# A change to a kernel

A Trainium2 kernel in raw Bass. Each change is traced through the code before it is run; then its result is given, and at the end why.

## The inputs

From the reference program:

~~~python
kernel_name = 'mk_early_fusion_d2_tok_img1024_r4_685913'
~~~

The reference program's inputs, by name, type and shape:

~~~text
x: float32 [16, 3, 96, 96]
txt: float32 [16, 128, 256]
L0_tok_cls_token: float32 [1, 1, 256]
L0_tok_cls_pos_embedding: float32 [1, 1, 256]
L0_tok_ln1_g: float32 [768]
L0_tok_ln1_b: float32 [768]
L0_tok_W: float32 [768, 256]
L0_tok_bias: float32 [256]
L0_tok_ln2_g: float32 [256]
L0_tok_ln2_b: float32 [256]
L0_attn_W_in: float32 [256, 560]
L0_attn_b_in: float32 [560]
L0_attn_A_log: float32 [16]
L0_attn_W_out: float32 [256, 256]
L0_attn_b_out: float32 [256]
L0_ffn_macro_w: float32 [256, 4]
L0_ffn_micro_w: float32 [4, 256, 2]
L0_ffn_gate_w: float32 [8, 256, 512]
L0_ffn_up_w: float32 [8, 256, 512]
L0_ffn_down_w: float32 [8, 512, 256]
L1_attn_Wq: float32 [256, 256]
L1_attn_bq: float32 [256]
L1_attn_Wk: float32 [256, 256]
L1_attn_bk: float32 [256]
L1_attn_Wv: float32 [256, 256]
L1_attn_bv: float32 [256]
L1_attn_Wf: float32 [256, 256]
L1_attn_bf: float32 [256]
L1_ffn_w1: float32 [4, 256, 1024]
L1_ffn_b1: float32 [4, 1024]
L1_ffn_w2: float32 [4, 1024, 256]
L1_ffn_b2: float32 [4, 256]
L1_ffn_wr: float32 [256, 4]
L1_ffn_br: float32 [4]
~~~

## The kernel

This version passes the check below. Parts that the changes do not touch are left out, as marked.

~~~python
from contextlib import ExitStack
import numpy as np
import concourse.bass as bass
from concourse import mybir
F32 = mybir.dt.float32
BF16 = mybir.dt.bfloat16
F16 = mybir.dt.float16
I32 = mybir.dt.int32
U32 = mybir.dt.uint32
ALU = mybir.AluOpType
ACT = mybir.ActivationFunctionType
AX = mybir.AxisListType.X
AXS = [mybir.AxisListType.X, mybir.AxisListType.XY]
P = 128
BATCH, TEXT, D = 16, 128, 256
GRID, PATCH, CH = 6, 16, 3
IMG = GRID * GRID + 1
SEQ = IMG + TEXT
PDIM = PATCH * PATCH * CH
PC = PDIM // P
KC = D // P
PER = 3
IT = -(-BATCH // PER)
IROWS = PER * IMG
IPAD = 112
LAST = BATCH - PER * (IT - 1)
NT = BATCH + IT
PB = IT * PER
NS = 16
SG = 3
SB = PB // SG
EPS = 1e-5
G0, E0, F0 = 4, 2, 512
SLOT0 = (BATCH * SEQ + G0 * (P - 1)) // P
W0N = 2 * KC * F0 + (F0 // P) * D
E1, F1, TOPK = 4, 1024, 2
SLOT1 = (TOPK * BATCH * SEQ + E1 * (P - 1)) // P
HF = F1 // F0
W1N = KC * F1 + (F1 // P) * D
W1W = E1 * W1N
PAY0 = D + E0
PAY1 = D + E1
TOKENS = NT * P
DUMP = 2 * TOKENS
RUNS = [(0, 6, P), (6, 6, P), (12, 4, P), (BATCH, IT - 1, IROWS), (NT - 1, 1, LAST * IMG)]
CW = 1024
NFULL = -(-BATCH * SEQ // P)
NCST = 3 * P + NT + 4 * NT + 4 * NFULL + SLOT1 + NT + TOPK * NT + 3
NCOL = 22
NWS = KC * (96 + D + D + 12)
XW0 = G0 * E0 * W0N
STOP = 5
# ... lines 53 to 59 stand in the diff
    return n + n % 2
class Region:
    def __init__(self, t, words, at=0):
        self.t, self.words, self.at = t, words, at
    def take(self, shape, dt=F32):
        n = int(np.prod(shape))
        words = n if dt not in (BF16, F16) else ceil_even(n) // 2
        assert self.at + words <= self.words, (self.at, words, self.words)
        ap = self.t[:, self.at:self.at + words]
        self.at += ceil_even(words)
        if dt != F32:
            ap = ap.bitcast(dt)
        if len(shape) == 1:
            return ap
        names = "abcdef"[:len(shape)]
        kw = {c: s for c, s in zip(names[1:], shape[1:])}
        return ap.rearrange(f"p ({' '.join(names)}) -> p {' '.join(names)}", **kw)
class Chain:
    def __init__(self, eng, sem):
        self.eng, self.sem, self.n, self.loop = eng, sem, 0, None
    def link(self, ins):
        ins.then_inc(self.sem, 1)
        if self.loop is None:
            self.n += 1
            self.eng.wait_ge(self.sem, self.n)
        else:
            self.loop[1] += 1
            self.eng.wait_ge(self.sem, self.loop[0] * self.loop[2] + (self.n + self.loop[1]))
    def begin(self, i, per):
        self.loop = [i, 0, per]
    def end(self, trips):
        assert self.loop[1] == self.loop[2], self.loop
        self.n += trips * self.loop[2]
        self.loop = None
C_BANKS = (7, 0)
Y_BANKS = (6, 7, 0)
def tile_rows(t):
    return P if t < BATCH else IROWS if t < NT - 1 else LAST * IMG
def token_tiles(eng, body, pair_of=None):
    with eng.Fori(0, BATCH // 2) as i:
        if pair_of is not None:
            pair_of[0] = i
        body(2 * i, P, 0)
        body(2 * i + 1, P, 1)
    with eng.Fori(0, (IT - 2) // 2) as j:
        body(BATCH + 2 * j, IROWS, 0)
        body(BATCH + 1 + 2 * j, IROWS, 1)
    body(NT - 2, IROWS, 0)
    body(NT - 1, LAST * IMG, 1)
def pipelined(eng, n, body):
    pairs = (n - 3) // 2
    body(0, 0, 0)
    body(1, 1, 0)
    with eng.Fori(1, 1 + pairs) as j:
        body(2 * j, 0, j)
        body(2 * j + 1, 1, j)
    for i in range(2 + 2 * pairs, n):
        body(i, i % 2, i // 2)
def known(i, value):
    return isinstance(i, int) and i == value
def batch_cols(view, t, rows):
    if rows == P:
        return view[:, :, bass.ds(t * SEQ + IMG, TEXT)]
    nb = rows // IMG
    part = view[:, :, bass.ds((t - BATCH) * (PER * SEQ), PER * SEQ)]
    return part.rearrange("p k (b s) -> p k b s", s=SEQ)[:, :, 0:nb, 0:IMG]
def wait_from(eng, sem, value):
    if isinstance(value, int) and value <= 0:
        return
    eng.wait_ge(sem, value)
def build(nc, txt, patches, wtok, cols, rows_a, consts, pe_table, wsmall, w0, wattn, rows_f, w1, wsmall1,
          b1rows, b2rows, out, stop=99):
    with ExitStack() as ctx:
        def sb(name, shape, dt=F32):
            return ctx.enter_context(nc.sbuf_tensor(name, shape, dt))
        def sem(name):
            return ctx.enter_context(nc.semaphore(name))
        h = sb("h", [P, NT, D])
        XW, YW = G0 * E0 * W0N, 16900
        X = sb("X", [P, XW])
        Y = sb("Y", [P, YW])
        stage = sb("stage", [P, 2, CW])
# ... lines 142 to 196 left out
        pt = ry.take([IT, PDIM])
# ... lines 198 to 203 left out
        rows = ry.take([6, D])
        r_g2, r_b2, r_tb, r_cls, r_cpos, r_bout = (rows[:, i, :] for i in range(6))
# ... lines 206 to 227 left out
        end = Region(X, XW, XW - (NSM1 + 2 * (F1 // P) * E1 + 2 * E1 * D))
# ... lines 229 to 236 left out
        XE = XW - (NSM1 + 2 * (F1 // P) * E1 + 2 * E1 * D)
        rx = Region(X, XE)
        wq, wk, wv, wf = (rx.take([KC, D]) for _ in range(4))
        tab = X[:, 4 * KC * D:NATT]
        k_cos, k_sin, k_nsin = (tab[:, i * SEQ:(i + 1) * SEQ] for i in range(3))
        k_maskA, k_maskB = tab[:, 3 * SEQ:3 * SEQ + P], tab[:, 3 * SEQ + P:4 * SEQ + P]
        rx.at = ceil_even(NATT)
        rowsF = rx.take([2, D])
        xnF = rx.take([2, D])
        xTi = rx.take([KC, PB * IMG])
        xTb = rx.take([2, KC, SEQ])
        qkT = rx.take([2, 2, KC, SEQ])
        qT, kT = qkT[:, :, 0], qkT[:, :, 1]
        tcos = rx.take([2, KC, SEQ])
        tsin = rx.take([2, KC, SEQ])
        vb = rx.take([2, 2, D])
        sA1, sB1 = rx.take([P]), rx.take([SEQ])
        pA, pB = rx.take([P]), rx.take([SEQ])
        pT1, pT2 = rx.take([SEQ]), rx.take([SEQ - P])
        oTb = rx.take([KC, P])
        oTi = rx.take([KC, PB * IMG])
        nmax, smax, psum_, rsum = (rx.take([2]) for _ in range(4))
        rg = Region(X, XE)
        b1b = rg.take([E1 * F1])
        early = Region(X, XE, rg.at)
        inrow1, intile1 = early.take([TOPK * NT, P], BF16), early.take([TOPK * NT, 3, SLOT1], BF16)
        back1 = rg.take([NT, D])
        mid1 = rg.take([2, F0])
        assert early.at <= rg.at
        pay1 = rg.take([NT, PAY1])
        back0 = pay1.rearrange("p t n -> p (t n)")[:, 0:NT * D].rearrange("p (t n) -> p t n", t=NT)
        wall1 = rg.take([SLOT1])
        x2G = rg.take([2, KC, P])
        x1in = rg.take([2, PAY1])
        y1buf = rg.take([2, D])
        x1h, x1l = rg.take([2, KC, P], F16), rg.take([2, KC, P], F16)
        hh1 = rg.take([2, F0])
        h1Th, h1Tl = rg.take([2, 4, P], F16), rg.take([2, 4, P], F16)
        csum = rg.take([D])
        w1h = Y[:, 0:W1W // 2].bitcast(F16)
        w1l = Y[:, W1W // 2:W1W].bitcast(F16)
        w0h = X[:, 0:XW // 2].bitcast(F16)
        w0l = X[:, XW // 2:XW].bitcast(F16)
        text_loaded = sem("text_loaded")
        patches_loaded = sem("patches_loaded")
        small_loaded = sem("small_loaded")
        consts_ready = sem("consts_ready")
        pads_zeroed = sem("pads_zeroed")
        dve_done = sem("dve_done")
        act_done = sem("act_done")
        var_ready = sem("var_ready")
        std_ready = sem("std_ready")
        nega_ready = sem("nega_ready")
        patch_normed = sem("patch_normed")
        patch_tr = sem("patch_tr")
        patch_copied = sem("patch_copied")
        tokb_psum = sem("tokb_psum")
        wt_scaled = sem("wt_scaled")
        tok_psum = sem("tok_psum")
        tok_added = sem("tok_added")
        tok_ready = sem("tok_ready")
        xn_ready = sem("xn_ready")
        xn_tr = sem("xn_tr")
        xT_copied = sem("xT_copied")
        bcd_psum = sem("bcd_psum")
        bc_copied = sem("bc_copied")
        dl_copied = sem("dl_copied")
        abs_ready = sem("abs_ready")
        sp_ready = sem("sp_ready")
        delta_ready = sem("delta_ready")
        decay_ready = sem("decay_ready")
        sc_ready = sem("sc_ready")
        y_psum = sem("y_psum")
        z_psum = sem("z_psum")
        g_ready = sem("g_ready")
        o_psum = sem("o_psum")
        h_added = sem("h_added")
        hb_added = sem("hb_added")
# ... lines 315 to 320 stand in the diff
        logits_ready = sem("logits_ready")
        sig_ready = sem("sig_ready")
        choice_ready = sem("choice_ready")
        count_psum = sem("count_psum")
        pay_ready = sem("pay_ready")
        x_in = [sem("x_in0"), sem("x_in1")]
        x_tr = sem("x_tr")
        x_w = sem("x_w")
        x_hi = sem("x_hi")
        x_lo = sem("x_lo")
        gate_psum = sem("gate_psum")
        up_psum = sem("up_psum")
        act_out = sem("act_out")
        h_ready = sem("h_ready")
        hT_psum = sem("hT_psum")
        hT_hi = sem("hT_hi")
        hT_lo = sem("hT_lo")
        y_done = sem("y_done")
        y_copied = sem("y_copied")
        y_out = [sem("y_out0"), sem("y_out1")]
        hot_ready = sem("hot_ready")
        map_psum = sem("map_psum")
        source_ready = sem("source_ready")
        dest_ready = sem("dest_ready")
        rows_stored = sem("rows_stored")
        taken_back = [sem(f"taken_back{i}") for i in range(len(RUNS))]
        added_back = sem("added_back")
        out_written = sem("out_written")
        slots_ready = sem("slots_ready")
        amax_ready = sem("amax_ready")
        amax_row = sem("amax_row")
        amax_all = sem("amax_all")
        amax_psum = sem("amax_psum")
        scale_ready = sem("scale_ready")
        attn_loaded = sem("attn_loaded")
        xTi_copied = sem("xTi_copied")
        xTb_copied = sem("xTb_copied")
        xTb_image = sem("xTb_image")
        q_psum = sem("q_psum")
        k_psum = sem("k_psum")
        v_psum = sem("v_psum")
        rope_mul = sem("rope_mul")
        rope_done = sem("rope_done")
        v_copied = sem("v_copied")
        s_psum = sem("s_psum")
        s_max = sem("s_max")
        p_exp = sem("p_exp")
        p_normed = sem("p_normed")
        pt_psum = sem("pt_psum")
        pt_copied = sem("pt_copied")
        ot_psum = sem("ot_psum")
        ot_copied = sem("ot_copied")
        pr_psum = sem("pr_psum")
        bf_added = sem("bf_added")
        h3_added = sem("h3_added")
        experts1_loaded = sem("experts1_loaded")
        small1_loaded = sem("small1_loaded")
        gb_ready = sem("gb_ready")
        gb_split = sem("gb_split")
        c_psum = sem("c_psum")
        biased = sem("biased")
        y_based = sem("y_based")
        NSMALL = 6
        class Layer0:
            scale, unscale = hscale[:, 0:1], hscale[:, 1:2]
            tiles, before, experts = SLOT0, 0, G0
            rows_in, rows_out = xs0, ys0
            wh, wl, per_expert = w0h, w0l, E0 * W0N
            x, y, xhi, xlo, mid, act_, hi, lo = xin, ybuf, xh, xl, sg, hh, hTh, hTl
            def w_in(e, k, up):
                return e * W0N + (up * KC + k) * F0
            def w_out(e, c):
                return e * W0N + 2 * KC * F0 + c * D
            ups, y_banks = 2, (6, 6)
        class Layer1:
            scale, unscale = hscale[:, 2:3], hscale[:, 3:4]
            tiles, before, experts = SLOT1, SLOT0, E1
            rows_in, rows_out = xs1, ys1
            wh, wl, per_expert = w1h, w1l, W1N
            x, y, xhi, xlo, mid, act_, hi, lo = x1in, y1buf, x1h, x1l, mid1, hh1, h1Th, h1Tl
# ... lines 401 to 406 left out
        def dump(sp):
# ... lines 408 to 413 left out
            if stop == 4:
                sp.wait_ge(h3_added, NT)
                sp.wait_ge(stage_free, AHEAD + XW // CW + W1W // CW)
            n = store_out(sp)
            sp.wait_ge(out_written, 16 * n)
        def store_out(sp, n=0):
            for k, (t, tiles, r) in enumerate(RUNS):
# ... lines 421 to 427 left out
                for b in range(PER * (t - BATCH), min(BATCH, PER * (t - BATCH + tiles))):
                    first = (b % PER) * IMG
                    sp.dma_start(out[b, 0:IMG, :], h[first:first + IMG, BATCH + b // PER, :]).then_inc(out_written, 16)
# ... lines 431 to 578 left out
        def ffn_pe(pe, L):
# ... lines 580 to 601 left out
            def product_out(i, s, base, slot):
# ... lines 603 to 605 left out
                for c in range(4):
                    off = base + L.w_out(s, c)
                    for n, (h_, w_) in enumerate(((L.hi, L.wh), (L.hi, L.wl), (L.lo, L.wh))):
# ... lines 609 to 638 left out
        def ffn_act(act, L):
# ... lines 640 to 650 left out
            def split_h(i, s):
                act.wait_ge(hT_psum, 2 * (L.before + i) + s + 1)
                nc.scalar.activation(L.hi[:, s, :, :].rearrange("p c r -> p (c r)"), PS[:, 4 + s, 0:F0], ACT.Copy,
# ... lines 654 to 716 left out
        def ffn_dve(dve, L):
# ... lines 718 to 739 left out
            def split_h(i, s):
                dve.wait_ge(hT_hi, 2 * (L.before + i) + s + 1)
                nc.vector.scalar_tensor_tensor(out=L.lo[:, s, :, :].rearrange("p c r -> p (c r)"), in0=PS[:, 4 + s, 0:F0],
                                               scalar=L.scale, in1=L.hi[:, s, :, :].rearrange("p c r -> p (c r)"),
# ... lines 744 to 799 left out
        def pe_rest(pe):
# ... lines 801 to 804 left out
            pe.wait_ge(stage_free, AHEAD + XW // CW)
# ... lines 806 to 818 left out
        def dve_rest(dve, chain, inverse_roots):
# ... lines 820 to 822 left out
            dve.wait_ge(stage_free, AHEAD + XW // CW)
            gate_up = w0h.rearrange("p (e n) -> p e n", e=G0 * E0)[:, :, 0:2 * KC * F0]
# ... lines 825 to 865 left out
        def sp_attention(sp):
# ... lines 867 to 871 left out
            first = XW // CW
            sp.wait_ge(added_back, len(RUNS))
            with sp.Fori(0, W1W // CW // 2) as n:
                for k in range(2):
                    sp.wait_ge(stage_free, first + 2 * n + (k + 1))
                    sp.dma_start(stage[:, k, :], w1[:, bass.ds((2 * n + k) * CW, CW)]).then_inc(stage_full[k], 16)
        def heads(eng, body):
            body(0, 0)
            body(1, 1)
            with eng.Fori(1, BATCH // 2 - 1) as j:
# ... lines 882 to 885 left out
        def pe_attention(pe):
            pe.wait_ge(attn_loaded, 32)
            for n in range(IT):
# ... lines 889 to 894 left out
            def text(b, slot):
                pe.wait_ge(xn_ready, NF + IT + b + 1)
                if known(b, 0):
                    pe.wait_ge(xTi_copied, IT)
# ... lines 899 to 948 left out
            project(0, 0)
            def batch(b, slot):
                scores(b, slot)
                if not known(b, BATCH - 1):
                    project(b + 1, 1 - slot)
                transpose_p(b, slot)
                if not known(b, 0):
                    out_text(b - 1, 1 - slot)
                if not (isinstance(b, int) and b >= BATCH - 2):
                    text(b + 2, slot)
                values(b, slot)
            heads(pe, batch)
            out_text(BATCH - 1, 1)
            for n in range(IT):
                r = tile_rows(BATCH + n)
                if n == 0:
                    pe.wait_ge(h3_added, BATCH)
                for m in range(KC):
                    ins = nc.tensor.matmul(PS[0:r, 6 - n, 0:D], oTi[:, m, n * IROWS:n * IROWS + r], wf[:, m, :],
                                           start=(m == 0), stop=(m == KC - 1))
                ins.then_inc(pr_psum, 1)
        def act_attention(act, roots):
            roots(5)
            for n in range(IT):
                act.wait_ge(xn_tr, AHEAD + NF + n + 1)
                nc.scalar.activation(xTi[:, :, n * IROWS:(n + 1) * IROWS],
                                     PS[:, 7, 0:KC * P].rearrange("p (k r) -> p k r", k=KC)[:, :, 0:IROWS],
                                     ACT.Copy).then_inc(xTi_copied, 1)
            def text(b, slot):
                act.wait_ge(xn_tr, AHEAD + NF + IT + b + 1)
                nc.scalar.activation(xTb[:, slot, :, IMG:SEQ], PS[:, 7, 0:KC * P].rearrange("p (k r) -> p k r", k=KC),
                                     ACT.Copy).then_inc(xTb_copied, 1)
            def exps(b):
                act.wait_ge(s_max, b + 1)
                nc.scalar.activation(pA, sA1, ACT.Exp, bias=nmax[:, 0:1], scale=SCALE, accum_out=psum_[:, 0:1])
                nc.scalar.activation(pB[0:SEQ - P, :], sB1[0:SEQ - P, :], ACT.Exp, bias=nmax[0:SEQ - P, 1:2], scale=SCALE,
                                     accum_out=psum_[0:SEQ - P, 1:2]).then_inc(p_exp, 1)
            def copy_pt(b):
                act.wait_ge(pt_psum, b + 1)
                nc.scalar.activation(pT1, PS[:, 4, 0:SEQ], ACT.Copy)
                nc.scalar.activation(pT2[0:SEQ - P, :], PS[0:SEQ - P, 4, SEQ:2 * SEQ - P], ACT.Copy).then_inc(pt_copied, 1)
            def copy_ot(b):
                act.wait_ge(ot_psum, b + 1)
                o_ = PS[:, 5, 0:KC * SEQ].rearrange("p (k r) -> p k r", k=KC)
                nc.scalar.activation(oTb, o_[:, :, IMG:SEQ], ACT.Copy).then_inc(ot_copied, 1)
                nc.scalar.activation(oTi[:, :, bass.ds(b * IMG, IMG)], o_[:, :, 0:IMG], ACT.Copy).then_inc(ot_copied, 1)
            def chunk(n, k, j):
                act.wait_ge(stage_full[k], 16 * (XW // CW // 2 + j + 1))
                nc.scalar.activation(w1h[:, bass.ds(n * CW, CW)], stage[:, k, :], ACT.Copy).then_inc(w_high, 1)
            act.wait_ge(small1_loaded, 32)
            nc.scalar.activation(gb1, c_b1c, ACT.Gelu).then_inc(gb_ready, 1)
            text(0, 0)
            text(1, 1)
            def run(b, slot, j):
                exps(b)
                copy_pt(b)
                if not (isinstance(b, int) and b >= BATCH - 2):
                    text(b + 2, slot)
                copy_ot(b)
                chunk(b, slot, j)
            run(0, 0, 0)
            run(1, 1, 0)
            with act.Fori(1, BATCH // 2 - 1) as j:
                run(2 * j, 0, j)
                run(2 * j + 1, 1, j)
            run(BATCH - 2, 0, BATCH // 2 - 1)
            run(BATCH - 1, 1, BATCH // 2 - 1)
        def pool_attention(pool):
            pool.wait_ge(attn_loaded, 32)
            pool.wait_ge(xTi_copied, IT)
            def image(b):
                pool.wait_ge(xn_tr, AHEAD + NF + IT + b + 1)
                nc.gpsimd.tensor_copy(xTb[:, b % 2, :, 0:IMG], xTi[:, :, b * IMG:(b + 1) * IMG]).then_inc(xTb_image, 1)
            def rope(b):
                pool.wait_ge(rope_mul, 2 * b + 2)
                nc.gpsimd.tensor_tensor(qkT[:, b % 2], tcos, tsin, ALU.add).then_inc(rope_done, 1)
            def bias(b):
                pool.wait_ge(xn_ready, NF + IT + b + 1)
# ... lines 1027 to 1033 stand in the diff
                pool.wait_ge(xn_ready, NF + n + 1)
                nc.gpsimd.tensor_tensor(h[:, BATCH + n, :], h[:, BATCH + n, :], rowsF[:, 1, :], ALU.add)\
                    .then_inc(bf_added, 1)
            image(0)
            image(1)
            bias(0)
            bias(1)
            rope(0)
            for b in range(BATCH):
                if b < BATCH - 1:
                    rope(b + 1)
                if b < BATCH - 2:
                    image(b + 2)
                    bias(b + 2)
                low(b)
        def dve_attention(dve, chain, inverse_roots):
            moments_of_all(dve, chain, 2)
            inverse_roots()
            dve.wait_ge(y_done, SLOT0)
            def norm(n, t, slot):
                dve.wait_ge(xn_tr, NF + n + 1)
                nc.vector.tensor_scalar(xnF[:, slot:slot + 1, :], h[:, bass.ds(t, 1), :], mv[:, bass.ds(t, 1), 0],
                                        rstd[:, bass.ds(t, 1)], ALU.subtract, ALU.mult).then_inc(xn_ready, 1)
            for n in range(IT):
                norm(n, BATCH + n, n % 2)
            dve.wait_ge(attn_loaded, 32)
            def rope(b):
                for i, (bank, bias, done) in enumerate(((0, c_bq, q_psum), (1, c_bk, k_psum))):
                    dve.wait_ge(done, b + 1)
                    for m in range(KC):
                        nc.vector.scalar_tensor_tensor(out=tcos[:, i, m, :], in0=PS[:, bank, m * SEQ:(m + 1) * SEQ],
                                                       scalar=bias[:, m:m + 1], in1=k_cos, op0=ALU.add, op1=ALU.mult)
                        ins = nc.vector.scalar_tensor_tensor(
                            out=tsin[:, i, m, :], in0=PS[:, bank, (1 - m) * SEQ:(2 - m) * SEQ],
                            scalar=bias[:, 1 - m:2 - m], in1=k_sin if m else k_nsin, op0=ALU.add, op1=ALU.mult)
                    ins.then_inc(rope_mul, 1)
            def copy_v(b, slot):
                dve.wait_ge(v_psum, b + 1)
                nc.vector.tensor_tensor(vb[:, slot, 0, :], PS[:, 2, 0:D], rowsF[:, 0, :], ALU.add)
                nc.vector.tensor_tensor(vb[0:SEQ - P, slot, 1, :], PS[0:SEQ - P, 2, D:2 * D], rowsF[0:SEQ - P, 0, :],
                                        ALU.add).then_inc(v_copied, 1)
            def maxima(b):
                dve.wait_ge(s_psum, b + 1)
                nc.vector.tensor_tensor(sA1, PS[:, 3, 0:P], k_maskA, ALU.add)
                chain.link(nc.vector.tensor_tensor_reduce(sB1[0:SEQ - P, :], PS[0:SEQ - P, 3, P:P + SEQ],
                                                          k_maskB[0:SEQ - P, :], 1.0, -3e38, ALU.add, ALU.max,
                                                          smax[0:SEQ - P, 1:2]))
                chain.link(nc.vector.tensor_reduce(smax[:, 0:1], sA1, AX, ALU.max))
                nc.vector.tensor_scalar(nmax, smax, -SCALE, None, ALU.mult).then_inc(s_max, 1)
            def normalise_p(b):
                dve.wait_ge(p_exp, b + 1)
                chain.link(nc.vector.reciprocal(rsum, psum_))
                nc.vector.tensor_scalar(pA, pA, rsum[:, 0:1], None, ALU.mult)
                nc.vector.tensor_scalar(pB[0:SEQ - P, :], pB[0:SEQ - P, :], rsum[0:SEQ - P, 1:2], None, ALU.mult)\
                    .then_inc(p_normed, 1)
            def add_text(b):
                dve.wait_ge(bf_added, IT + b + 1)
                dve.wait_ge(pr_psum, b + 1)
                hb = h[:, bass.ds(b, 1), :]
                nc.vector.tensor_tensor(hb, PS[:, 6, 0:D].unsqueeze(1), hb, ALU.add).then_inc(h3_added, 1)
                dve.wait_ge(h3_added, b + 1)
                nc.vector.bn_stats(stats[:, bass.ds(b, 1), 0, :], hb).then_inc(stats_ready, 1)
            chain.link(nc.vector.memset(smax[:, :], 0.0))
            chain.link(nc.vector.memset(psum_[:, :], 1.0))
            dve.wait_ge(gb_ready, 1)
            chain.link(nc.vector.tensor_copy(gbh, gb1))
            nc.vector.tensor_tensor(gbl, gb1, gbh, ALU.subtract).then_inc(gb_split, 1)
            norm(IT, 0, 0)
            norm(IT + 1, 1, 1)
            rope(0)
            copy_v(0, 0)
            def batch(b, slot):
                maxima(b)
                if not (isinstance(b, int) and b >= BATCH - 2):
                    norm(b + (IT + 2), b + 2, slot)
                normalise_p(b)
                if not known(b, BATCH - 1):
                    rope(b + 1)
# ... lines 1112 to 1117 left out
            with dve.Fori(1, BATCH // 2 - 1) as j:
# ... lines 1119 to 1125 left out
            for n in range(IT):
                r = tile_rows(BATCH + n)
# ... lines 1128 to 1148 left out
        def pe_experts1(pe):
            pe.wait_ge(small1_loaded, 32)
            pe.wait_ge(stage_free, AHEAD + XW // CW + W1W // CW)
# ... lines 1152 to 1162 left out
            pe_route(pe, (3, 1), x2G, pay1, wr1, 4, 1)
            pe_scale(pe, 1)
            pe_count(pe, 1)
            pe_slots(pe, 1, TOPK * NT, SLOT1, inrow1, intile1)
            pe.wait_ge(slots_ready, 2)
            pe.wait_ge(dest_ready, 2)
            ffn_pe(pe, Layer1)
        def pool_experts1(pool):
            ffn_pool(pool, Layer1)
        def dve_experts1(dve, chain, inverse_roots):
            moments_of_all(dve, chain, 3)
            inverse_roots()
            dve_norm(dve, pay1)
            def add_bias(a_):
                chain.link(nc.vector.tensor_reduce(amax[:, 3:4], c_b1c, AX, ALU.max, apply_absolute_value=True))
                chain.link(nc.vector.scalar_tensor_tensor(out=a_, in0=a_, scalar=float(D), in1=amax[:, 3:4],
                                                          op0=ALU.mult, op1=ALU.add))
            dve.wait_ge(stage_free, AHEAD + XW // CW + W1W // CW)
            dve_bound(dve, chain, w1h.rearrange("p (e n) -> p e n", e=E1)[:, :, 0:KC * F1], add_bias)
            dve_scale(dve, chain, 1)
            dve.wait_ge(c_psum, 1)
            for i, bank in enumerate(C_BANKS):
                ins = nc.vector.tensor_tensor(rest1[:, 2 * i:2 * i + 2, :], PS[:, bank, :].rearrange("p (e n) -> p e n", e=2),
                                              b2all[:, 2 * i:2 * i + 2, :], ALU.add)
            chain.link(ins)
            chain.link(nc.vector.tensor_tensor(csum, rest1[:, 0, :], rest1[:, 1, :], ALU.add))
            for e in (2, 3):
                chain.link(nc.vector.tensor_tensor(csum, csum, rest1[:, e, :], ALU.add))
            chain.link(nc.vector.tensor_tensor(rest1, b2all, rest1, ALU.subtract))
            chain.link(nc.vector.tensor_tensor(rest1, rest1, csum.unsqueeze(1).broadcast_to([P, E1, D]), ALU.add))
            dve.wait_ge(route_psum, 2 * NT)
            lg, l2 = ra[:, 0:4, :], ra[:, 4:8, :]
            nc.vector.tensor_tensor(lg, PS[:, 6, 0:4 * NT].rearrange("p (t g) -> p g t", g=4),
                                    c_br.unsqueeze(2).broadcast_to([P, 4, NT]), ALU.add).then_inc(logits_ready, 1)
            dve.wait_ge(logits_ready, 2)
            v1, v2 = ra[:, 8, :], ra[:, 9, :]
            first_max(chain, lg, v1, oh[:, 0])
            chain.link(nc.vector.scalar_tensor_tensor(out=l2, in0=oh[:, 0], scalar=-1e30, in1=lg, op0=ALU.mult, op1=ALU.add))
            first_max(chain, l2, v2, oh[:, 1])
            nc.vector.tensor_tensor(rb[:, 1, :], v2, v1, ALU.subtract).then_inc(logits_ready, 1)
            dve.wait_ge(sig_ready, 2)
            ga, gb_ = gates[:, 0, :], gates[:, 1, :]
            chain.link(nc.vector.tensor_scalar(ra[:, 10, :], rb[:, 0, :], 1.0, None, ALU.add))
            chain.link(nc.vector.reciprocal(ga, ra[:, 10, :]))
            chain.link(nc.vector.tensor_tensor(gb_, ga, rb[:, 0, :], ALU.mult))
            chain.link(nc.vector.tensor_tensor(rb[:, 4:8, :], oh[:, 0], over(ga, 4), ALU.mult))
            chain.link(nc.vector.tensor_tensor(rb[:, 8:12, :], oh[:, 1], over(gb_, 4), ALU.mult))
            chain.link(nc.vector.tensor_tensor(rb[:, 4:8, :], rb[:, 4:8, :], rb[:, 8:12, :], ALU.add))
            chain.link(nc.vector.tensor_copy(pay1[:, :, D:PAY1], rb[:, 4:8, :].rearrange("p g t -> p t g")))
            dve.sem_inc(pay_ready, 1)
            positions(dve, chain, TOPK, SLOT1, 1, inrow1, intile1)
            ffn_dve(dve, Layer1)
            for k, (t, n, r) in enumerate(RUNS):
                dve.wait_ge(taken_back[k], 16 * 3)
                for c, part in enumerate((back0, back1)):
                    nc.vector.tensor_tensor(h[0:r, t:t + n, :], h[0:r, t:t + n, :], part[0:r, t:t + n, :], ALU.add)\
                        .then_inc(added_back, 1)
                    dve.wait_ge(added_back, len(RUNS) + 2 * k + c + 1)
        @block.sync
        def _(sp):
            sp.dma_start(pt[0:IPAD, :, :], patches.rearrange("j r f -> r j f")).then_inc(patches_loaded, 16)
            sp.dma_start(wt, wtok).then_inc(small_loaded, 16)
            sp.dma_start(ccols[:, 0:20], cols).then_inc(small_loaded, 16)
            sp.dma_start(rows.rearrange("p a n -> p (a n)"), rows_a.broadcast_to([P, 6 * D])).then_inc(small_loaded, 16)
            sp.dma_start(cst[:, :], consts).then_inc(small_loaded, 16)
            sp.dma_start(petab[0:IPAD, :], pe_table).then_inc(small_loaded, 16)
            sp.dma_start(wsm[:, :], wsmall).then_inc(small_loaded, 16)
            sp.dma_start(h[:, 0:BATCH, :], txt.rearrange("b s d -> s b d")).then_inc(text_loaded, 16)
            with sp.Fori(0, XW // CW // 2) as n:
                for k in range(2):
                    sp.wait_ge(stage_free, 2 * n + (k + 1))
                    sp.dma_start(stage[:, k, :], w0[:, bass.ds((2 * n + k) * CW, CW)]).then_inc(stage_full[k], 16)
            if stop <= 2:
                dump(sp)
                return
            sp_rest(sp)
            dump(sp)
# ... lines 1240 to 1246 stand in the diff
        def _(pool):
            nc.gpsimd.memset(onesb[:, :], 1.0).then_inc(consts_ready, 1)
            nc.gpsimd.memset(onesf[:, :], 1.0).then_inc(consts_ready, 1)
            nc.gpsimd.memset(xT[:, :, BATCH * SEQ:], 0.0).then_inc(pads_zeroed, 1)
            pool.wait_ge(pads_zeroed, 1)
            nc.gpsimd.memset(h[96:P, BATCH:NT, :], 0.0).then_inc(pads_zeroed, 1)
            pool.wait_ge(pads_zeroed, 2)
            pool.sem_inc(stage_free, 2)
            split_chunks(pool, w0h, w0l, XW, 0)
            if stop > 2:
                pool_rest(pool)
        @block.scalar
        def _(act):
            chain = Chain(act, act_done)
            pair_of = [0]
            def roots(n):
                act.wait_ge(var_ready, n)
                nc.scalar.activation(std, var, ACT.Sqrt).then_inc(std_ready, 1)
            def high_half(high, n, k, j):
                act.wait_ge(stage_full[k], 16 * (j + 1))
                nc.scalar.activation(high[:, bass.ds(n * CW, CW)], stage[:, k, :], ACT.Copy).then_inc(w_high, 1)
            act.wait_ge(small_loaded, 16 * NSMALL)
            chain.link(nc.scalar.activation(c_nega, c_alog, ACT.Exp))
            nc.scalar.mul(c_nega, c_nega, -1.0).then_inc(nega_ready, 1)
            roots(1)
            for j in range(IT):
                for half in range(2):
                    act.wait_ge(patch_tr, 2 * j + half + 1)
                    if j >= 2:
                        act.wait_ge(tok_psum, j - 1)
                    bank = PS[:, 1 + 2 * (j % 2) + half, 0:3 * IPAD].rearrange("p (c r) -> p c r", c=3)
                    nc.scalar.activation(pT[:, j % 2, 3 * half:3 * half + 3, :], bank, ACT.Copy)\
                        .then_inc(patch_copied, 1)
                high_half(w0h, j, j % 2, j // 2)
            roots(2)
            act.sem_inc(xT_copied, AHEAD)
            roots(3)
            def copy_xT(t, rows, slot):
                act.wait_ge(xn_tr, t + 1 + AHEAD)
                src = PS[:, slot, 0:KC * P].rearrange("p (k r) -> p k r", k=KC)[:, :, 0:rows]
                if rows != P:
                    src = src.rearrange("p k (b s) -> p k b s", s=IMG)
                nc.scalar.activation(batch_cols(xT, t, rows), src, ACT.Copy).then_inc(xT_copied, 1)
            act.wait_ge(pads_zeroed, 2)
            token_tiles(act, copy_xT)
            for n in range(9):
                g, c = n // 3, (n % 3) * 2 * SEQ
                act.wait_ge(bcd_psum, n + 1)
                nc.scalar.activation(sD[32 * g:32 * g + 32, c:c + 2 * SEQ], PS[64:96, n % 2 + 2, 0:2 * SEQ],
                                     ACT.Identity, bias=c_bcd[64:96, :]).then_inc(dl_copied, 1)
            act.wait_ge(dl_copied, 9)
            chain.link(nc.scalar.activation(sA[0:96, :], sD[0:96, :], ACT.Abs))
            chain.link(nc.scalar.activation(sA[0:96, :], sA[0:96, :], ACT.Exp, scale=-1.0))
            nc.scalar.activation(sA[0:96, :], sA[0:96, :], ACT.Ln, bias=1.0).then_inc(sp_ready, 1)
            act.wait_ge(delta_ready, 1)
            nc.scalar.activation(sA[0:96, :], sD[0:96, :], ACT.Exp, scale=c_nega).then_inc(decay_ready, 1)
            def gelu_z(t, rows, slot):
                for m in range(KC):
                    act.wait_ge(z_psum, t + 1)
# ... lines 1306 to 1316 stand in the diff
        @block.tensor
        def _(pe):
            pe.wait_ge(small_loaded, 16 * NSMALL)
            for c in range(PC):
                ins = nc.tensor.matmul(PS[:, 0, 0:D], c_b1[:, c:c + 1].broadcast_to([P, P]), wt[:, c, :],
                                       start=(c == 0), stop=(c == PC - 1))
            ins.then_inc(tokb_psum, 1)
            def tok_matmul(j):
                pe.wait_ge(patch_copied, 2 * j + 2)
                if j == 0:
                    pe.wait_ge(wt_scaled, 1)
                if j >= 2:
                    pe.wait_ge(tok_added, j - 1)
                for c in range(PC):
                    ins = nc.tensor.matmul(PS[0:IPAD, 5 + j % 2, 0:D], pT[:, j % 2, c, :], wt[:, c, :],
                                           start=(c == 0), stop=(c == PC - 1))
                ins.then_inc(tok_psum, 1)
            for j in range(IT):
                pe.wait_ge(patch_normed, j + 1)
                if j >= 2:
                    pe.wait_ge(patch_copied, 2 * j - 2)
                for half in range(2):
                    for c in range(3):
                        ins = nc.tensor.transpose(PS[:, 1 + 2 * (j % 2) + half, c * IPAD:(c + 1) * IPAD],
                                                  pt[0:IPAD, j, (3 * half + c) * P:(3 * half + c + 1) * P],
                                                  k_ident[0:IPAD, 0:IPAD])
                    ins.then_inc(patch_tr, 1)
                if j >= 1:
                    tok_matmul(j - 1)
            tok_matmul(IT - 1)
            pe.sem_inc(xn_tr, AHEAD)
            def tr(t, rows, slot):
                pe.wait_ge(xn_ready, t + 1)
                pe.wait_ge(xT_copied, t + 1)
                for k in range(KC):
                    ins = nc.tensor.transpose(PS[:, slot, k * P:(k + 1) * P], xn[:, slot, k * P:(k + 1) * P], k_ident)
                ins.then_inc(xn_tr, 1)
            token_tiles(pe, tr)
            for n in range(PB // 2):
                if n == 0:
                    pe.wait_ge(xT_copied, NT + AHEAD)
                if n >= 2:
                    pe.wait_ge(bc_copied, n - 1)
                    pe.wait_ge(dl_copied, n - 1)
                for k in range(KC):
                    ins = nc.tensor.matmul(PS[0:96, 2 + n % 2, 0:2 * SEQ], wbcd[:, k, :],
                                           xT[:, k, 2 * n * SEQ:2 * (n + 1) * SEQ], start=(k == 0), stop=(k == KC - 1))
                ins.then_inc(bcd_psum, 1)
            def scan_sum():
                pe.wait_ge(sc_ready, 2)
                for t in range(NT):
                    b0 = t if t < BATCH else (t - BATCH) * PER
                    g, b = b0 // SB, b0 % SB
                    nb = min(PER, BATCH - b0)
                    rows_ = P if t < BATCH else nb * IMG
                    c = SB * IMG + b * TEXT if t < BATCH else b * IMG
                    part = sA[32 * g:32 * g + 32, c:c + rows_]
                    ins = nc.tensor.matmul(PS[0:rows_, Y_BANKS[g], t:t + 1], part, onesf[32 * g:32 * g + 32, 0:1],
                                           start=True, stop=True)
                ins.then_inc(y_psum, 1)
            def z_matmul(t, rows, slot):
                for m in range(KC):
                    out_ = PS[:, 2 + slot, m * P:m * P + rows]
                    if rows != P:
                        out_ = out_.rearrange("p (b s) -> p b s", s=IMG)
                    for k in range(KC):
                        rhs = batch_cols(xT, t, rows)[:, k]
                        ins = nc.tensor.matmul(out_, wz[:, k, m * P:(m + 1) * P], rhs, start=(k == 0),
                                               stop=(k == KC - 1))
                ins.then_inc(z_psum, 1)
            def o_matmul(t, rows, slot):
                pe.wait_ge(g_ready, t + 1)
                pe.wait_ge(h_added, t + 1)
                for k in range(KC):
                    ins = nc.tensor.matmul(PS[0:rows, 4 + slot, 0:D], gT[:, slot, k, 0:rows], wout[:, k, :],
                                           start=(k == 0), stop=(k == KC - 1))
                ins.then_inc(o_psum, 1)
# ... lines 1394 to 1399 left out
            with pe.Fori(1, BATCH // 2) as i:
# ... lines 1401 to 1404 left out
            for t in range(BATCH, NT):
                z_matmul(t, tile_rows(t), t % 2)
                o_matmul(t - 1, tile_rows(t - 1), (t - 1) % 2)
            o_matmul(NT - 1, tile_rows(NT - 1), (NT - 1) % 2)
# ... lines 1409 to 1412 left out
        def _(dve):
# ... lines 1414 to 1429 left out
            for j in range(IT):
# ... lines 1431 to 1433 left out
            for j in range(IT):
# ... lines 1435 to 1437 left out
            for j in range(IT):
# ... lines 1439 to 1454 left out
            for j in range(IT):
# ... lines 1456 to 1459 left out
            dve.wait_ge(tok_added, IT)
            for j in range(IT):
                ins = nc.vector.bn_stats(stats[0:IPAD, BATCH + j, 0, :], h[0:IPAD, BATCH + j, :])
            chain.link(ins)
            for j in range(IT):
# ... lines 1465 to 1468 left out
            for j in range(IT):
# ... lines 1470 to 1473 left out
            chain.link(nc.vector.tensor_tensor(image, image, r_g2[0:IPAD, :].unsqueeze(1).broadcast_to([IPAD, IT, D]),
                                               ALU.mult))
            nc.vector.tensor_tensor(image, image, petab[0:IPAD, :].unsqueeze(1).broadcast_to([IPAD, IT, D]),
# ... lines 1477 to 1485 left out
            def norm(t, rows, slot):
# ... lines 1487 to 1489 left out
            token_tiles(dve, norm)
# ... lines 1491 to 1504 left out
            for lo, hi, at_ in ((0, IMG, 0), (IMG, SEQ, SB * IMG)):
                state, cc = (v[0:96, :].rearrange("p (b s) -> p b s", s=SEQ)[:, :, lo:hi] for v in (sS, sC))
                nc.vector.tensor_tensor(sA[0:96, at_:at_ + SB * (hi - lo)].rearrange("p (b s) -> p b s", b=SB),
# ... lines 1508 to 1516 left out
            def add_scan(t, rows, slot):
                ht = h[0:rows, bass.ds(t, 1), :]
                dve.wait_ge(o_psum, t + 1)
                nc.vector.scalar_tensor_tensor(out=ht, in0=PS[0:rows, 4 + slot, 0:D].unsqueeze(1),
                                               scalar=yv[0:rows, bass.ds(t, 1)], in1=ht, op0=ALU.mult, op1=ALU.add)\
                    .then_inc(h_added, 1)
                dve.wait_ge(h_added, t + 1 + AHEAD)
                nc.vector.tensor_tensor(ht, ht, r_bout[0:rows, :].unsqueeze(1), ALU.add).then_inc(hb_added, 1)
                dve.wait_ge(hb_added, t + 1)
                nc.vector.bn_stats(stats[:, bass.ds(t, 1), 0, :], h[:, bass.ds(t, 1), :]).then_inc(stats_ready, 1)
            token_tiles(dve, add_scan)
# ... lines 1528 to 1571 left out
def lay_out(i):
# ... lines 1573 to 1576 left out
    patches = np.zeros((IT, IPAD, PDIM), np.float32)
    patches[:, :IROWS] = pt.reshape(IT, IROWS, PDIM)
# ... lines 1579 to 1630 left out
~~~

## The check

Each version is built for the chip and then run in the instruction-level simulator with its race detector on. The run must end, and the outputs must be finite and agree with the reference within bounds. A version can fail by a data race, a semaphore race, a deadlock, NaN or inf, wrong values, a read of memory that it has not written, or a refusal by the build. The simulator fills memory that was never written with NaN and refuses most reads of bytes that still belong to an earlier tile. The race detector takes semaphore waits and drains, with what follows from them, as order. Queue order serves between TensorE's matmuls and transposes, except in the row-tile case below; on another engine it does not order a compute instruction's write after an earlier compute instruction's read, whatever the distance. It also counts as data races, when nothing orders them, two engines on one PSUM bank and 32-partition quadrant, reads included; two matmuls from different row tiles of one tiling mode into one bank and quadrant; and two Pool instructions in which different Q7 cores both read or both write the same 16 partitions, the cores being counted from each operand's start partition. A wait on an engine's compute instruction covers its earlier compute instructions. Most reads of SBUF or PSUM bytes last written under another tensor's name are refused, padding included.

## Change 1, to the kernel above

~~~diff
--- before.py
+++ after.py
@@ -53,7 +53,8 @@
 SCALE = float(D) ** -0.5
 NATT = 4 * KC * D + 3 * SEQ + P + SEQ
 NSM1 = 4 * KC + (F1 // P) * E1 + E1
-EARLY = XW0 // CW - BATCH
+ALONE = 12
+LATE = XW0 // CW - IT - ALONE
 AHEAD = 2
 SAT = 17.0
 def ceil_even(n):
@@ -315,6 +316,7 @@
         stage_full = [sem("stage_full0"), sem("stage_full1")]
         stage_free = sem("stage_free")
         w_high = sem("w_high")
+        own_high = sem("own_high")
         x2_copied = sem("x2_copied")
         stats_ready = sem("stats_ready")
         route_psum = sem("route_psum")
@@ -1027,7 +1029,7 @@
                 nc.gpsimd.tensor_tensor(h[:, b, :], h[:, b, :], rowsF[:, 1, :], ALU.add).then_inc(bf_added, 1)
             def low(n):
                 k = n % 2
-                pool.wait_ge(w_high, XW // CW + n + 1)
+                pool.wait_ge(w_high, XW // CW - ALONE + n + 1)
                 nc.gpsimd.tensor_tensor(w1l[:, n * CW:(n + 1) * CW], stage[:, k, :], w1h[:, n * CW:(n + 1) * CW],
                                         ALU.subtract).then_inc(stage_free, 1)
             for n in range(IT):
@@ -1240,7 +1242,12 @@
         def split_chunks(pool, hi, lo, words, first):
             for n in range(first, first + words // CW):
                 cols_ = slice((n - first) * CW, (n - first + 1) * CW)
-                pool.wait_ge(w_high, n + 1)
+                if IT <= n < IT + ALONE:
+                    pool.wait_ge(stage_full[n % 2], 16 * (n // 2 + 1))
+                    nc.gpsimd.tensor_copy(hi[:, cols_], stage[:, n % 2, :]).then_inc(own_high, 1)
+                    pool.wait_ge(own_high, n - IT + 1)
+                else:
+                    pool.wait_ge(w_high, n + 1 if n < IT else n + 1 - ALONE)
                 nc.gpsimd.tensor_tensor(lo[:, cols_], stage[:, n % 2, :], hi[:, cols_], ALU.subtract)\
                     .then_inc(stage_free, 1)
         @block.gpsimd
@@ -1306,11 +1313,16 @@
                     ins = nc.scalar.activation(gT[:, slot, m, 0:rows], PS[:, 2 + slot, m * P:m * P + rows], ACT.Gelu,
                                                bias=c_bz[:, m:m + 1])
                 ins.then_inc(g_ready, 1)
-                if rows == P:
-                    high_half(w0h, t + EARLY, slot, pair_of[0] + EARLY // 2)
-            for n in range(IT, EARLY):
-                high_half(w0h, n, n % 2, n // 2)
-            token_tiles(act, gelu_z, pair_of)
+            first = IT + ALONE
+            with act.Fori(0, LATE // 2) as i:
+                for k in range(2):
+                    gelu_z(2 * i + k, P, k)
+                    high_half(w0h, 2 * i + (k + first), k, i + first // 2)
+            with act.Fori(LATE // 2, BATCH // 2) as i:
+                for k in range(2):
+                    gelu_z(2 * i + k, P, k)
+            for t in range(BATCH, NT):
+                gelu_z(t, tile_rows(t), t % 2)
             if stop <= 2:
                 return
             act_rest(act, roots)
~~~

### Trace

**Step 1. Hunks in order.**
- Constants: `EARLY` goes; `ALONE = 12` and `LATE = XW0 // CW - IT - ALONE` come.
- A new semaphore, `own_high`.
- `low(n)` in `pool_attention`: the threshold on `w_high` drops by `ALONE`.
- `split_chunks`: for `IT <= n < IT + ALONE`, Pool waits on `stage_full`, copies `stage` into `hi` and waits on `own_high`. Otherwise it waits on a renumbered `w_high`. `stage_free` is raised as before.
- Scalar block: the `range(IT, EARLY)` loop and `token_tiles(act, gelu_z, pair_of)` are replaced by two Fori loops and a static tail; `high_half` leaves `gelu_z`.

**Step 2. Numbers.** W0N = 2·2·512 + 4·256 = 3072. XW0 = 4·2·3072 = 24576 = XW, so there are 24 chunks. IT = 6, BATCH = 16, NT = 22. LATE = 24 − 6 − 12 = 6, and `first = IT + ALONE` = 18. Both are even, so the `// 2` divisions lose nothing. W1N = 2048 + 2048 = 4096 and W1W = 16384, which gives 16 chunks.

**Step 3. Is every chunk's high half written exactly once?** ACT's patch loop writes 0..5 with `high_half(w0h, j, ...)`. Pool writes 6..17. ACT's first Fori has i = 0, 1, 2 with `2 * i + (k + first)`: 18, 19, then 20, 21, then 22, 23. The sets are disjoint and total 24. Columns go up to 23·1024 + 1024 = 24576, the exact width of `w0h`.

**Step 4. Do the `stage_full` thresholds name the right DMA?** Chunk n is transfer n//2 + 1 on slot n % 2. Pool at n = 6 waits `stage_full[0]` ≥ 16·4, and chunks 0, 2, 4, 6 make four. At n = 11: slot 1, 16·6, from 1, 3, 5, 7, 9, 11. At n = 17: slot 1, 16·9. ACT at i = 0, k = 0 has j = 9 and waits 160, the tenth transfer on slot 0, chunk 18. At i = 2, k = 1 it waits 16·12 = 192, chunk 23. Could two DMAs on one slot overlap and mix their partial counts? SP waits `stage_free` ≥ n + 1 before chunk n, with 2 given by `pool.sem_inc(stage_free, 2)`, so chunk n − 2 has been released first. Only one transfer per slot semaphore is in flight. The full-count rule in the Trainium skill's "DMA: Bandwidth & Descriptors" is met.

**Step 5. `w_high` numbering.** Increments 1..6 come from chunks 0..5 and 7..12 from 18..23. Pool waits n + 1 for n < 6. For n = 18 it waits 18 + 1 − 12 = 7, for n = 20 it waits 9, and for n = 23 it waits 12. Each names the increment of its own chunk. In attention, ACT's `chunk` raises 13..28. `low(0)` waits 24 − 12 + 0 + 1 = 13, `low(7)` waits 20, `low(15)` waits 28. ACT's `chunk` still waits 16·(12 + j + 1) on `stage_full`, correct because the DMA counts did not change.

**Step 6. Pool's own read after write.** The copy writes `hi[:, cols_]` and the subtract reads it. `own_high` reaches n − 5 with that copy, and the wait is `n - IT + 1`: 1 at n = 6, 6 at n = 11, 12 at n = 17. No other printed line raises `own_high`. The wait also orders the copy's read of `stage` before the subtract's `stage_free` increment, so SP's DMA of chunk n + 2 cannot overwrite a slot still being copied. That possible race is closed.

**Step 7. Neighbours on Pool.** Subtract 6 may still run when copy 7 starts. Subtract 6 reads slot 0 and hi columns 6144..7167; copy 7 reads slot 1 and writes columns 7168..8191. Nothing overlaps. All operands start at partition 0 and cover 128, so each core keeps its own 16 partitions, and the cross-core warning of "GPSIMD Engine Reference" is not triggered. The fp32 to fp16 copy is SBUF to SBUF, with no PSUM operand. A rounding difference between Pool and ACT would be taken up by `lo`, which subtracts the stored `hi`.

**Step 8. Do these bytes belong to someone else at the earlier time?** Chunks 6..17 now reach X words 3072..9215 and 15360..21503 during the early phase; formerly ACT wrote their high halves after the scan. Printed early buffers such as `pt` and `rows` come from `ry`, the Y side. The declarations of the scan buffers and `xT` are left out. By size, `xT` takes 2·2970 = 5940 words. Five scan arrays of 990 need 4950, which could fit in Y's 16900 by reusing the patch area. No printed line puts an early buffer in X, but this is not fully closed.

**Step 9. Gelu coverage.** The first Fori gives t = 0..5, the second (i = 3..7) t = 6..15, and the static tail t = 16..21 with slot t % 2. The old walk gave 16 slot 0, 17 slot 1, up to 20 slot 0 and 21 slot 1: identical. `tile_rows(21)` = LAST·IMG = 37, since LAST = 16 − 15 = 1. `g_ready` still totals 22. PSUM bank 2 + slot is read after `z_psum` ≥ t + 1. For `gT[slot]` reuse, the visible PE tail issues o(t − 1) after z(t), so o(t − 2) precedes z(t) and the `z_psum` wait covers it. `pair_of` stays defined but unused, which is harmless.

**Step 10. Deadlock?** Pool needs ACT only for chunks 0..5, then DMAs alone through 17. ACT at chunk 18 needs `stage_free` ≥ 19, which is 2 + 17 releases (chunks 0..16); Pool reaches that without ACT. Chunk 20 needs chunk 18 released, which follows `w_high` 7. PE's o_matmul waits `g_ready`, raised before each `high_half`. No cycle closes.

**Step 11. Which orders disappear with the moved waits?** `w_high` formerly reached 24 after gelu 15; now it reaches 12 after gelu 5. `stage_free` = 26 can therefore come while ACT is still at tile 6. PE and DVE meet that wait in their own rest parts. PE gets there after o_matmul(21), hence after `g_ready` 22. DVE gets there after `add_scan`, hence after `o_psum` 22. Readers of `w0h` remain covered: `stage_free` follows each copy or each `w_high`. Pool and SP can enter `pool_rest` and `sp_rest` earlier, and those bodies are not printed. In the printed attention part SP gates the w1 loads with `added_back`, and Pool gates on `attn_loaded`. Whether the first rest instructions have such gates cannot be settled here.

**Step 12. Names and space.** `EARLY` has no remaining printed use. `own_high` is one more semaphore on a printed list. No SBUF is added.

**Step 13. Weighing.** No fault was found in the printed lines. The riskiest new access is Pool's `tensor_copy` into `hi` from `stage`. It is closed by `pool.wait_ge(stage_full[n % 2], 16 * (n // 2 + 1))` before it and `pool.wait_ge(own_high, n - IT + 1)` after it. What remains is a lost order in the unprinted rest parts or an early tenant of X, either of which could appear as a data race. The forecast is a pass.

Verdict before the run: it passes the check (chance of passing: 82 in 100).

### Result

The version passed the check.

## Why change 1 passed

A near version failed with a semaphore race:

~~~text
SemaphoreRace: Activation (I-1262) increments semaphore 138:w_high from 18 to 19 and is not ordered after Pool (I-236)'s wait for it >= 18, which can be met by Pool (I-234) (incremented it to 18) and also by this update: on hardware the wait may pass after either.
~~~

From that version to this one:

~~~diff
--- before.py
+++ after.py
@@ -317,4 +317,5 @@
         stage_free = sem("stage_free")
         w_high = sem("w_high")
+        own_high = sem("own_high")
         x2_copied = sem("x2_copied")
         stats_ready = sem("stats_ready")
@@ -1029,5 +1030,5 @@
             def low(n):
                 k = n % 2
-                pool.wait_ge(w_high, XW // CW + n + 1)
+                pool.wait_ge(w_high, XW // CW - ALONE + n + 1)
                 nc.gpsimd.tensor_tensor(w1l[:, n * CW:(n + 1) * CW], stage[:, k, :], w1h[:, n * CW:(n + 1) * CW],
                                         ALU.subtract).then_inc(stage_free, 1)
@@ -1244,6 +1245,8 @@
                 if IT <= n < IT + ALONE:
                     pool.wait_ge(stage_full[n % 2], 16 * (n // 2 + 1))
-                    nc.gpsimd.tensor_copy(hi[:, cols_], stage[:, n % 2, :]).then_inc(w_high, 1)
-                pool.wait_ge(w_high, n + 1)
+                    nc.gpsimd.tensor_copy(hi[:, cols_], stage[:, n % 2, :]).then_inc(own_high, 1)
+                    pool.wait_ge(own_high, n - IT + 1)
+                else:
+                    pool.wait_ge(w_high, n + 1 if n < IT else n + 1 - ALONE)
                 nc.gpsimd.tensor_tensor(lo[:, cols_], stage[:, n % 2, :], hi[:, cols_], ALU.subtract)\
                     .then_inc(stage_free, 1)
~~~

The easiest place to break was the handover at chunks 17 and 18. Pool makes the high halves of chunks 6 to 17, ACT those of 18 to 23. Pool now signals itself on `own_high` and waits `n - IT + 1`; ACT alone raises `w_high`. Each threshold therefore names one increment: `w_high` 1..6 and 7..12 for this weight, 13..28 in attention, with `low(n)` lowered by `ALONE` to match.

In the near version both engines raised `w_high`. For n = 17 Pool's copy raised it to 18 and Pool waited for >= 18. ACT's increment to 19 is likely chunk 18's; the message gives no chunk. ACT's `high_half` waits only for chunk 18's DMA, which needs `stage_free` >= 19: the initial 2 and releases of chunks 0..16. Nothing makes it follow chunk 17's wait or the increment of Pool's copy that the wait counts. If ACT's increment lands while Pool's copy is still running, the count reaches 18 without that copy, and the subtract may read an unfinished `hi`. The message states the rule: the wait can be met by Pool's increment and also by ACT's unordered one. That harm on a chip is not shown here; it was not run there.

The order is sound now because ACT's increment for chunk 18 cannot satisfy `own_high` >= 12.

The trace in hindsight. The forecast was right. Steps 5 and 6 decided it: `w_high` numbers name ACT's own increments, and `own_high` gets 12, all from Pool's copies. One side remark is false: step 8 says that ACT formerly wrote the high halves of chunks 6..17 after the scan. The old `range(IT, EARLY)` loop, with `EARLY` = 8, wrote chunks 6 and 7 right after ACT raised `decay_ready`, with no wait for the scan. The forecast does not rest on it. Step 10 recounted the key fact, that ACT's chunk 18 needs releases only through chunk 16, but used it for deadlock alone; the trace never asked whether an ACT increment could meet a Pool wait early, which is the risk the separate semaphore removes. Step 8 rested on omitted declarations and guessed sizes, step 11 on omitted rest bodies, and step 9 partly on the left-out PE lines. The pass settles both doubts for the simulator: no early tenant of X and no lost order was reported.

To carry over. When part of one engine's work moves to another engine, check whether both would raise the same semaphore, and for each wait whether the other engine's next increment is ordered neither after the wait nor after the increments that it counts; then renumber every later threshold.
